# First hand-synchronised kernel for a pre-norm layer: additive attention by folded weights, top-2 routing, and shared and routed experts

A Trainium2 kernel in raw Bass, reviewed for correctness before it was run.

## The reference

~~~python
import numpy as np
import jax
import jax.numpy as jnp
def _softmax(x, axis=-1):
    return jax.nn.softmax(x, axis=axis)
def _gelu(x):
    return jax.nn.gelu(x, approximate=True)
def _silu(x):
    return jax.nn.silu(x)
def _sigmoid(x):
    return jax.nn.sigmoid(x)
def _layernorm(x, axis=-1, eps=1e-05):
    m = jnp.mean(x, axis=axis, keepdims=True)
    v = jnp.var(x, axis=axis, keepdims=True)
    return (x - m) / jnp.sqrt(v + eps)
def _scatter_add(tgt, idx, src, axis=0):
    return tgt.at[idx].add(src)
def _segment_sum(src, seg, n):
    return jax.ops.segment_sum(src, seg, n)
kernel_name = 'mk_seq_preln_d1_jaxref_r4_123956'
def setup_inputs(seed: int=0):
    np.random.seed(seed)
    _w = jnp.asarray
    def _L0_attn_setup():
        import jax, jax.numpy as jnp
        import numpy as np
        B, S, D, H = (4, 1024, 256, 16)
        DH = D // H
        key = jax.random.key(seed)
        ks = jax.random.split(key, 6)
        std = 0.02
        return {'hidden_states': jax.random.normal(ks[0], (B, S, D), jnp.float32), 'Wq': jax.random.normal(ks[1], (D, D), jnp.float32) * std, 'bq': jnp.zeros((D,), jnp.float32), 'Wqa': jax.random.normal(ks[2], (D, H), jnp.float32) * std, 'bqa': jnp.zeros((H,), jnp.float32), 'Wk': jax.random.normal(ks[3], (D, D), jnp.float32) * std, 'bk': jnp.zeros((D,), jnp.float32), 'Wka': jax.random.normal(ks[4], (D, H), jnp.float32) * std, 'bka': jnp.zeros((H,), jnp.float32), 'Wt': jax.random.normal(ks[5], (D, D), jnp.float32) * std, 'bt': jnp.zeros((D,), jnp.float32)}
    _L0_attn_in = _L0_attn_setup()
    def _L0_ffn_setup():
        import jax, jax.numpy as jnp
        import numpy as np
        D, H, O, E, TOPK = (256, 1024, 256, 8, 2)
        B, S = (4, 256)
        key = jax.random.key(seed)
        ks = jax.random.split(key, 12)
        std = 0.02
        return {'hidden_states': jax.random.normal(ks[0], (B, S, D), dtype=jnp.float32), 'norm_weight': jnp.ones((D,), dtype=jnp.float32), 'router_w': jax.random.normal(ks[1], (E, D), dtype=jnp.float32) * std, 'sw1': jax.random.normal(ks[2], (D, H), dtype=jnp.float32) * (1.0 / np.sqrt(D)), 'sb1': jnp.zeros((H,), dtype=jnp.float32), 'sw2': jax.random.normal(ks[3], (H, O), dtype=jnp.float32) * (1.0 / np.sqrt(H)), 'sb2': jnp.zeros((O,), dtype=jnp.float32), 'ew1': jax.random.normal(ks[4], (E, D, H), dtype=jnp.float32) * (1.0 / np.sqrt(D)), 'eb1': jnp.zeros((E, H), dtype=jnp.float32), 'ew2': jax.random.normal(ks[5], (E, H, O), dtype=jnp.float32) * (1.0 / np.sqrt(H)), 'eb2': jnp.zeros((E, O), dtype=jnp.float32)}
    _L0_ffn_in = _L0_ffn_setup()
    _d = {'L0_attn_hidden_states': _L0_attn_in['hidden_states'], 'L0_attn_Wq': _L0_attn_in['Wq'], 'L0_attn_bq': _L0_attn_in['bq'], 'L0_attn_Wqa': _L0_attn_in['Wqa'], 'L0_attn_bqa': _L0_attn_in['bqa'], 'L0_attn_Wk': _L0_attn_in['Wk'], 'L0_attn_bk': _L0_attn_in['bk'], 'L0_attn_Wka': _L0_attn_in['Wka'], 'L0_attn_bka': _L0_attn_in['bka'], 'L0_attn_Wt': _L0_attn_in['Wt'], 'L0_attn_bt': _L0_attn_in['bt'], 'L0_ffn_norm_weight': _L0_ffn_in['norm_weight'], 'L0_ffn_router_w': _L0_ffn_in['router_w'], 'L0_ffn_sw1': _L0_ffn_in['sw1'], 'L0_ffn_sb1': _L0_ffn_in['sb1'], 'L0_ffn_sw2': _L0_ffn_in['sw2'], 'L0_ffn_sb2': _L0_ffn_in['sb2'], 'L0_ffn_ew1': _L0_ffn_in['ew1'], 'L0_ffn_eb1': _L0_ffn_in['eb1'], 'L0_ffn_ew2': _L0_ffn_in['ew2'], 'L0_ffn_eb2': _L0_ffn_in['eb2']}
    _x0 = _d['L0_attn_hidden_states']
    _d['L0_attn_hidden_states'] = jax.random.normal(jax.random.fold_in(jax.random.key(seed), 1), (2, 2048, 256), dtype=_x0.dtype)
    del _x0
    return _d
def reference(L0_attn_hidden_states, L0_attn_Wq, L0_attn_bq, L0_attn_Wqa, L0_attn_bqa, L0_attn_Wk, L0_attn_bk, L0_attn_Wka, L0_attn_bka, L0_attn_Wt, L0_attn_bt, L0_ffn_norm_weight, L0_ffn_router_w, L0_ffn_sw1, L0_ffn_sb1, L0_ffn_sw2, L0_ffn_sb2, L0_ffn_ew1, L0_ffn_eb1, L0_ffn_ew2, L0_ffn_eb2):
    def _L0_attn_ref(hidden_states, Wq, bq, Wqa, bqa, Wk, bk, Wka, bka, Wt, bt):
        import jax, jax.numpy as jnp
        import numpy as np
        B, S, D, H = (4, 1024, 256, 16)
        DH = D // H
        b, s, dm = hidden_states.shape
        h = bqa.shape[0]
        dh = dm // h
        scale = 1.0 / np.sqrt(dh)
        mixed_q = hidden_states @ Wq + bq
        mixed_k = hidden_states @ Wk + bk
        q_score = (mixed_q @ Wqa + bqa) * scale
        q_w = jax.nn.softmax(q_score, axis=1)
        pooled_q = jnp.einsum('bsh,bshd->bhd', q_w, mixed_q.reshape(b, s, h, dh))
        pooled_q = pooled_q.reshape(b, 1, dm)
        mixed_qk = mixed_k * pooled_q
        k_score = (mixed_qk @ Wka + bka) * scale
        k_w = jax.nn.softmax(k_score, axis=1)
        pooled_k = jnp.einsum('bsh,bshd->bhd', k_w, mixed_qk.reshape(b, s, h, dh))
        wv = pooled_k[:, None, :, :] * mixed_q.reshape(b, s, h, dh)
        wv = wv.reshape(b, s, dm)
        return wv @ Wt + bt + mixed_q
    def _L0_ffn_ref(hidden_states, norm_weight, router_w, sw1, sb1, sw2, sb2, ew1, eb1, ew2, eb2):
        import jax, jax.numpy as jnp
        import numpy as np
        D, H, O, E, TOPK = (256, 1024, 256, 8, 2)
        B, S = (4, 256)
        b, s, d = hidden_states.shape
        var = jnp.mean(jnp.square(hidden_states), axis=-1, keepdims=True)
        normed = hidden_states * jax.lax.rsqrt(var + 1e-08) * norm_weight
        shared = jnp.maximum(normed @ sw1 + sb1, 0.0) @ sw2 + sb2
        flat = normed.reshape(-1, d)
        T = flat.shape[0]
        probs = jax.nn.sigmoid(flat @ router_w.T)
        scores, idx = jax.lax.top_k(probs, TOPK)
        w = scores / (jnp.sum(scores, axis=-1, keepdims=True) + 1e-06)
        comb = jnp.zeros((T, E), dtype=flat.dtype)
        comb = comb.at[jnp.arange(T)[:, None], idx].add(w)
        h = jnp.maximum(jnp.einsum('td,edh->teh', flat, ew1) + eb1[None, :, :], 0.0)
        eo = jnp.einsum('teh,eho->teo', h, ew2) + eb2[None, :, :]
        routed = jnp.einsum('teo,te->to', eo, comb)
        return shared + routed.reshape(b, s, -1)
    x = L0_attn_hidden_states
    x = x + _L0_attn_ref(_layernorm(x, axis=-1), L0_attn_Wq, L0_attn_bq, L0_attn_Wqa, L0_attn_bqa, L0_attn_Wk, L0_attn_bk, L0_attn_Wka, L0_attn_bka, L0_attn_Wt, L0_attn_bt)
    x = x + _L0_ffn_ref(_layernorm(x, axis=-1), L0_ffn_norm_weight, L0_ffn_router_w, L0_ffn_sw1, L0_ffn_sb1, L0_ffn_sw2, L0_ffn_sb2, L0_ffn_ew1, L0_ffn_eb1, L0_ffn_ew2, L0_ffn_eb2)
    return x
_drawn_inputs = setup_inputs
def setup_inputs(seed=0):
    import zlib
    import numpy as np
    out = dict(_drawn_inputs(seed))
    spreads = {'L0_attn_bq': (0.0, 0.1),
     'L0_attn_bqa': (0.0, 2.0),
     'L0_attn_bk': (0.0, 0.624),
     'L0_attn_bka': (0.0, 2.0),
     'L0_attn_bt': (0.0, 0.1),
     'L0_ffn_norm_weight': (1.0, 0.2),
     'L0_ffn_sb1': (0.0, 0.1),
     'L0_ffn_sb2': (0.0, 0.1),
     'L0_ffn_eb1': (0.0, 0.1),
     'L0_ffn_eb2': (0.0, 0.1)}
    factors = {'L0_attn_Wqa': 47.661, 'L0_attn_Wk': 25.165, 'L0_attn_Wka': 33.281, 'L0_attn_Wt': 5.296}
    for name, (base, spread) in spreads.items():
        noise = np.random.default_rng([zlib.crc32(name.encode()), seed]).standard_normal(out[name].shape)
        drawn = base * np.exp(spread * noise) if base else spread * noise
        out[name] = jnp.asarray(drawn.astype(out[name].dtype))
    for name, factor in factors.items():
        out[name] = (out[name] * factor).astype(out[name].dtype)
    return out
~~~

## The kernel

A first version; none has passed the check yet.

The kernel computes the whole layer in fp32 with explicit semaphores on all five engines. Attention is folded: scores come from `Wq·Wqa`, tokens are pooled before projection, and the output becomes one matrix per sample, `Wq(diag(pk)Wt + I)`. Routing ranks tokens with triangular matmuls and scans, scatters rows into 256-row expert blocks in DRAM, and runs 39 blocks with double-buffered weights. The first sample's shared expert covers the scatter and the second sample's covers the gather; gathered rows are then combined in `x_sb`.

~~~python
from contextlib import ExitStack
import numpy as np
import concourse.bass as bass
from concourse import mybir
ALU = mybir.AluOpType
ACT = mybir.ActivationFunctionType
F32 = mybir.dt.float32
I32 = mybir.dt.int32
U32 = mybir.dt.uint32
X = mybir.AxisListType.X
P = 128
D, KD = 256, 2
H, MH = 1024, 8
E = 8
NH = 16
B, S = 2, 2048
T = B * S
NT = T // P
CH = 8
NC = NT // CH
BLK = 256
NB = (2 * T - E) // BLK + E
NBP = NB + 1
SH = S // BLK
W2 = KD * H
WROW = 2 * W2
EPS_LN, EPS_RMS, EPS_W = 1e-5, 1e-8, 1e-6
SCALE = float(D // NH) ** -0.5
MAXT = S * B // BLK
C_ID, C_TRI, C_ONE = 0, P, 2 * P
C_EYE = 3 * P
C_HM = C_EYE + KD * D
C_SEL = C_HM + KD * NH
C_IOTA = C_SEL + 2 * NH
C_SCAN = C_IOTA + NT * E
C_THR = C_SCAN + E * NT
C_BLK = C_THR + E * MAXT
C_HALF = C_BLK + NBP * E
C_ALL = C_HALF + NT
A_WQ, A_WK, A_WT = 0, KD * D, 2 * KD * D
A_WQT, A_WKT = 3 * KD * D, 4 * KD * D
A_WQA = 5 * KD * D
A_WKA = A_WQA + KD * 32
A_BQ = A_WKA + KD * 32
A_BK = A_BQ + KD
A_NW = A_BK + KD
A_RW = A_NW + KD
A_BQA = A_RW + KD * E
A_BKA = A_BQA + 1
A_ALL = A_BKA + 1
def build(nc, x, consts, attn, bt, wpack, b1pack, b2pack, out):
    with ExitStack() as ctx:
        def sb(name, shape, dt=F32):
            return ctx.enter_context(nc.sbuf_tensor(name, shape, dt))
        def ps(name, shape):
            return ctx.enter_context(nc.psum_tensor(name, shape, F32))
        def sem(name):
            return ctx.enter_context(nc.semaphore(name))
        xs = nc.dram_tensor("expert_in", [NB * BLK, D], F32).ap()
        ys = nc.dram_tensor("expert_out", [NB * BLK, D], F32).ap()
        x_sb = sb("x_sb", [P, NT, D])
        z_sb = sb("z_sb", [P, NT, D])
        xT = sb("xT", [P, KD, T])
        cst = sb("cst", [P, C_ALL])
        att = sb("att", [P, A_ALL])
        bt_bc = sb("bt_bc", [P, D])
        cbc = sb("cbc", [P, B, D])
        bqrep = sb("bqrep", [P, KD, P])
        stats = sb("stats", [P, NT, 6])
        ssum = sb("ssum", [P, NT])
        sdif = sb("sdif", [P, NT])
        sm2 = sb("sm2", [P, NT])
        mean = sb("mean", [P, NT])
        var = sb("var", [P, NT])
        vare = sb("vare", [P, NT])
        rstd = sb("rstd", [P, NT])
        rr = sb("rr", [P, NT])
        rr2 = sb("rr2", [P, NT])
        rr3 = sb("rr3", [P, NT])
        zscale = sb("zscale", [P, NT])
        aq = sb("aq", [P, KD, 32])
        bk_ = sb("bk_", [P, KD, B * 32])
        gk = sb("gk", [P, KD, B, 32])
        prob = sb("prob", [64, S])
        eT = sb("eT", [P, S // P, B * NH])
        pool_sb = sb("pool_sb", [P, KD, B * NH])
        dtmp = sb("dtmp", [P, KD, B, NH])
        dred = sb("dred", [P, KD, B])
        pq = sb("pq", [P, KD, B])
        pk = sb("pk", [P, KD, B])
        small = sb("small", [64, 8])
        sel = sb("sel", [64, 2 * NH])
        fold = sb("fold", [P, 2, KD, B, D])
        gt, mt = fold[:, 0], fold[:, 1]
        pr = sb("pr", [P, NT, E])
        pr2 = sb("pr2", [P, NT, E])
        ra = sb("ra", [P, NT, E])
        oh1 = sb("oh1", [P, NT, E])
        oh2 = sb("oh2", [P, NT, E])
        oh = sb("oh", [P, NT, E])
        top = sb("top", [P, 8, NT])
        tot = sb("tot", [P, E, NT])
        inc = sb("inc", [P, E, NT])
        posm = sb("posm", [P, E, NT])
        blk = sb("blk", [P, 4, E])
        thr = sb("thr", [P, E, MAXT])
        bcmp = sb("bcmp", [P, NBP, E])
        eidf = sb("eidf", [P, NBP])
        eid = sb("eid", [P, NBP], I32)
        pos = sb("pos", [P, 2, NT], U32)
        w = sb("w", [P, 2, WROW])
        b1 = sb("b1", [P, 2, MH])
        b2 = sb("b2", [P, 2, D])
        xin = sb("xin", [P, 2, 2, D])
        xt = sb("xt", [P, 2, KD, BLK])
        hid = sb("hid", [P, MH, BLK])
        yo = sb("yo", [P, 2, 2, D])
        ring = fold[:].rearrange("p a k b d -> p (a k) b d")
        psT = ps("psT", [P, 2, 512])
        psU = ps("psU", [P, 4, 512])
        psD = ps("psD", [P, 2, 512])
        ident = cst[:, C_ID:C_ID + P]
        tri = cst[:, C_TRI:C_TRI + P]
        ones = cst[:, C_ONE:C_ONE + P]
        iota = cst[:, C_IOTA:C_IOTA + NT * E].rearrange("p (t e) -> p t e", e=E)
        wq = att[:, A_WQ:A_WQ + KD * D].rearrange("p (k n) -> p k n", k=KD)
        wk = att[:, A_WK:A_WK + KD * D].rearrange("p (k n) -> p k n", k=KD)
        wt = att[:, A_WT:A_WT + KD * D].rearrange("p (k n) -> p k n", k=KD)
        wqT = att[:, A_WQT:A_WQT + KD * D].rearrange("p (k n) -> p k n", k=KD)
        wkT = att[:, A_WKT:A_WKT + KD * D].rearrange("p (k n) -> p k n", k=KD)
        wqa = att[:, A_WQA:A_WQA + KD * 32].rearrange("p (k n) -> p k n", k=KD)
        wka = att[:, A_WKA:A_WKA + KD * 32].rearrange("p (k n) -> p k n", k=KD)
        rwT = att[:, A_RW:A_RW + KD * E].rearrange("p (k n) -> p k n", k=KD)
        hm = cst[:, C_HM:C_HM + KD * NH].rearrange("p (k h) -> p k h", k=KD)
        eye = cst[:, C_EYE:C_EYE + KD * D].rearrange("p (k n) -> p k n", k=KD)
        logits = psD[:, 0, 0:NT * E]
        x_rows = x.rearrange("b (t p) d -> p (b t) d", p=P)
        out_rows = out.rearrange("b (t p) d -> p (b t) d", p=P)
        xs_rows = xs.rearrange("(n p) d -> p n d", p=P)
        ys_rows = ys.rearrange("(n p) d -> p n d", p=P)
        xs_zero = xs.rearrange("(p n) d -> p (n d)", p=P)
        ZW = NB * BLK * D // P
        x_loaded = [sem(f"x_loaded{c}") for c in range(NC)]
        cst_loaded, att_loaded, bt_loaded = sem("cst_loaded"), sem("att_loaded"), sem("bt_loaded")
        w_loaded = [sem("w_loaded0"), sem("w_loaded1")]
        b2_loaded = [sem("b2_loaded0"), sem("b2_loaded1")]
        xin_loaded = [sem("xin_loaded0"), sem("xin_loaded1")]
        y_stored = [sem("y_stored0"), sem("y_stored1")]
        zero_made, zero_filled = sem("zero_made"), sem("zero_filled")
        dve_step, pool_step = sem("dve_step"), sem("pool_step")
        var_ready, rstd_ready = sem("var_ready"), sem("rstd_ready")
        xn_ready, xnT_ps, xnT_ready = sem("xn_ready"), sem("xnT_ps"), sem("xnT_ready")
        fold_ps, fold_sb = sem("fold_ps"), sem("fold_sb")
        score_ps, bias_ready, prob_ready = sem("score_ps"), sem("bias_ready"), sem("prob_ready")
        sel_ready, probT_ps, probT_ready = sem("sel_ready"), sem("probT_ps"), sem("probT_ready")
        pooled_ps, pooled_sb = sem("pooled_ps"), sem("pooled_sb")
        headed_ps, headed_sb = sem("headed_ps"), sem("headed_sb")
        mix_ready, m_ps, m_ready, cbc_ready = sem("mix_ready"), sem("m_ps"), sem("m_ready"), sem("cbc_ready")
        xc_ready, proj_ps, x1_ready = sem("xc_ready"), sem("proj_ps"), sem("x1_ready")
        var2_ready, zscale_ready = sem("var2_ready"), sem("zscale_ready")
        z_ready, zT_ps, zT_ready = sem("z_ready"), sem("zT_ps"), sem("zT_ready")
        logits_ps, el_ready, onehot_ready = sem("logits_ps"), sem("el_ready"), sem("onehot_ready")
        rank_ps, routed = sem("rank_ps"), sem("routed")
        scattered = sem("scattered")
        up_ps, hid_ready, down_done, out_done = sem("up_ps"), sem("hid_ready"), sem("down_done"), sem("out_done")
        blkT_ps, blkT_ready = sem("blkT_ps"), sem("blkT_ready")
        bias_added = sem("bias_added")
        gathered = [sem(f"gathered{r}") for r in range(4)]
        combined, out_stored = sem("combined"), sem("out_stored")
        block = ctx.enter_context(nc.Block())
        @block.sync
        def _(sp):
            for c in range(NC):
                sp.dma_start(x_sb[:, c * CH:(c + 1) * CH, :],
                             x_rows[:, c * CH:(c + 1) * CH, :]).then_inc(x_loaded[c], 16)
            sp.dma_start(w[:, 1, :], wpack[E]).then_inc(w_loaded[1], 16)
            sp.dma_start(b1[:, 1, :], b1pack[E]).then_inc(w_loaded[1], 16)
            sp.dma_start(b2[:, 1, :], b2pack[E:E + 1, :].to_broadcast([P, D])).then_inc(b2_loaded[1], 16)
            sp.wait_ge(zero_made, 1)
            flat = hid[:].rearrange("p m n -> p (m n)")
            done = 0
            while done < ZW:
                n = min(MH * BLK, ZW - done)
                sp.dma_start(xs_zero[:, done:done + n], flat[:, 0:n]).then_inc(zero_filled, 16)
                done += n
            def weights(j, s):
                e = sp.value_load(eid[0:1, bass.ds(j, 1)], min_val=0, max_val=E - 1)
                sp.dma_start(w[:, s, :], wpack[bass.ds(e, 1)].rearrange("a p n -> (a p) n")).then_inc(w_loaded[s], 16)
                sp.dma_start(b1[:, s, :], b1pack[bass.ds(e, 1)].rearrange("a p n -> (a p) n")).then_inc(w_loaded[s], 16)
                return e
            def rows(j, s):
                sp.dma_start(xin[:, s, :, :], xs_rows[:, bass.ds(2 * j, 2), :]).then_inc(xin_loaded[s], 16)
            def second_bias(e, s):
                sp.dma_start(b2[:, s, :], b2pack[bass.ds(e, 1), :].to_broadcast([P, D])).then_inc(b2_loaded[s], 16)
            def store(j, s):
                sp.dma_start(ys_rows[:, bass.ds(2 * j, 2), :], yo[:, s, :, :]).then_inc(y_stored[s], 16)
            sp.wait_ge(routed, 1)
            e0 = weights(0, 0)
            second_bias(e0, 0)
            sp.wait_ge(scattered, 16 * 2 * NT)
            rows(0, 0)
            rows(1, 1)
            sp.wait_ge(down_done, SH)
            e1 = weights(1, 1)
            sp.wait_ge(bias_added, SH)
            second_bias(e1, 1)
            def step(j, s):
                sp.wait_ge(down_done, SH - 1 + j)
                e = weights(j, s)
                rows(j, s)
                sp.wait_ge(out_done, SH - 1 + j)
                second_bias(e, s)
                store(j - 2, s)
            with sp.Fori(0, (NB - 3) // 2) as i:
                step(2 * i + 2, 0)
                step(2 * i + 3, 1)
            step(NB - 1, 0)
            sp.wait_ge(down_done, SH + NB - 1)
            sp.dma_start(w[:, 1, :], wpack[E]).then_inc(w_loaded[1], 16)
            sp.dma_start(b1[:, 1, :], b1pack[E]).then_inc(w_loaded[1], 16)
            sp.wait_ge(out_done, SH + NB - 1)
            sp.dma_start(b2[:, 1, :], b2pack[E:E + 1, :].to_broadcast([P, D])).then_inc(b2_loaded[1], 16)
            store(NB - 2, 1)
            sp.wait_ge(out_done, SH + NB)
            store(NB - 1, 0)
            with sp.Fori(0, SH) as i:
                for b in range(B):
                    sp.wait_ge(combined, 4 * i + 2 * b + 2)
                    sp.dma_start(out_rows[:, bass.ds(2 * i + b * (NT // B), 2), :],
                                 x_sb[:, bass.ds(2 * i + b * (NT // B), 2), :]).then_inc(out_stored, 16)
            sp.wait_ge(out_stored, 16 * 2 * SH)
        @block.gpsimd
        def _(pool):
            nc.gpsimd.memset(hid[:], 0.0).then_inc(zero_made, 1)
            count = [0]
            def link(ins):
                count[0] += 1
                ins.then_inc(pool_step, 1)
                pool.wait_ge(pool_step, count[0])
            half = cst[:, C_HALF:C_HALF + CH]
            pool.wait_ge(cst_loaded, 16)
            for c in range(NC):
                a, z = c * CH, (c + 1) * CH
                pool.wait_ge(var_ready, c + 1)
                nc.gpsimd.tensor_tensor(rstd[:, a:z], vare[:, a:z], half, ALU.pow).then_inc(rstd_ready, 1)
            pool.wait_ge(cbc_ready, 1)
            pool.wait_ge(xn_ready, NT)
            for t in range(NT):
                nc.gpsimd.tensor_tensor(x_sb[:, t, :], x_sb[:, t, :], cbc[:, t // (NT // B), :],
                                        ALU.add).then_inc(xc_ready, 1)
            for c in range(NC):
                a, z = c * CH, (c + 1) * CH
                pool.wait_ge(var2_ready, c + 1)
                link(nc.gpsimd.tensor_tensor(rr[:, a:z], vare[:, a:z], half, ALU.pow))
                link(nc.gpsimd.tensor_tensor(rr2[:, a:z], rr[:, a:z], rr[:, a:z], ALU.mult))
                link(nc.gpsimd.tensor_tensor(rr2[:, a:z], rr2[:, a:z], var[:, a:z], ALU.mult))
                link(nc.gpsimd.tensor_scalar(rr2[:, a:z], rr2[:, a:z], EPS_RMS, None, ALU.add))
                link(nc.gpsimd.tensor_tensor(rr3[:, a:z], rr2[:, a:z], half, ALU.pow))
                nc.gpsimd.tensor_tensor(zscale[:, a:z], rr3[:, a:z], rr[:, a:z], ALU.mult).then_inc(zscale_ready, 1)
            pool.wait_ge(zero_filled, 16 * (-(-ZW // (MH * BLK))))
            pool.wait_ge(routed, 1)
            for t in range(NT):
                for k in range(2):
                    nc.gpsimd.indirect_dma_start(
                        xs, bass.IndirectOffsetOnAxis(pos[:, k, t:t + 1], 0), z_sb[:, t, :], None
                    ).then_inc(scattered, 16)
            pool.wait_ge(y_stored[0], 16 * ((NB + 1) // 2))
            pool.wait_ge(y_stored[1], 16 * (NB // 2))
            for n in range(NT):
                i, q = divmod(n, 4)
                t = 2 * i + q % 2 + (q // 2) * (NT // B)
                if n >= 4:
                    pool.wait_ge(combined, n - 3)
                for k in range(2):
                    nc.gpsimd.indirect_dma_start(
                        ring[:, q, k, :], None, ys, bass.IndirectOffsetOnAxis(pos[:, k, t:t + 1], 0)
                    ).then_inc(gathered[q], 16)
        @block.tensor
        def _(pe):
            mm = nc.tensor.matmul
            pe.wait_ge(att_loaded, 16)
            pe.wait_ge(cst_loaded, 16)
            for k in range(KD):
                for n in range(KD):
                    mm(psD[:, 1, 32 * k:32 * k + 32], wqT[:, n, k * P:(k + 1) * P], wqa[:, n, :],
                       start=(n == 0), stop=(n == KD - 1))
            for b in range(B):
                for n in range(KD):
                    last = mm(psD[32 * b:32 * b + 32, 1, 64:65], wqa[:, n, :], att[:, A_BQ + n:A_BQ + n + 1],
                              start=(n == 0), stop=(n == KD - 1))
            last.then_inc(fold_ps, 1)
            for q in range(NT // 2):
                pe.wait_ge(xn_ready, 2 * q + 2)
                if q >= 2:
                    pe.wait_ge(xnT_ready, q - 1)
                for tt in range(2):
                    for k in range(KD):
                        last = nc.tensor.transpose(psT[:, q % 2, k * 256 + tt * P:k * 256 + (tt + 1) * P],
                                                   z_sb[:, 2 * q + tt, k * P:(k + 1) * P], ident)
                last.then_inc(xnT_ps, 1)
            def scores(lhs):
                for g in range(4):
                    for b in range(B):
                        for k in range(KD):
                            last = mm(psU[32 * b:32 * b + 32, g, :], lhs(k, b),
                                      xT[:, k, b * S + g * 512:b * S + (g + 1) * 512],
                                      start=(k == 0), stop=(k == KD - 1))
                last.then_inc(score_ps, 1)
            def pool_tokens(r):
                pe.wait_ge(prob_ready, r + 1)
                pe.wait_ge(sel_ready, r + 1)
                for i in range(S // P):
                    last = mm(psD[:, 0, 32 * i:32 * i + 32], prob[:, i * P:(i + 1) * P], sel[:, :],
                              start=True, stop=True)
                last.then_inc(probT_ps, 1)
                pe.wait_ge(probT_ready, r + 1)
                for k in range(KD):
                    for b in range(B):
                        o = 128 + k * B * NH + b * NH
                        for i in range(S // P):
                            last = mm(psD[:, 1, o:o + NH], z_sb[:, b * (S // P) + i, k * P:(k + 1) * P],
                                      eT[:, i, b * NH:(b + 1) * NH], start=(i == 0), stop=(i == S // P - 1))
                last.then_inc(pooled_ps, 1)
                pe.wait_ge(pooled_sb, r + 1)
                wmat = (wq, wk)[r]
                for n in range(KD):
                    for k in range(KD):
                        last = mm(psD[:, 1, 256 + 32 * n:288 + 32 * n], wmat[:, k, n * P:(n + 1) * P],
                                  pool_sb[:, k, :], start=(k == 0), stop=(k == KD - 1))
                last.then_inc(headed_ps, 1)
            pe.wait_ge(fold_sb, 1)
            pe.wait_ge(xnT_ready, NT // 2)
            scores(lambda k, b: aq[:, k, :])
            pool_tokens(0)
            pe.wait_ge(headed_sb, 1)
            for k in range(KD):
                for n in range(KD):
                    mm(psD[:, 1, 64 * k:64 * k + 64], wkT[:, n, k * P:(k + 1) * P],
                       gk[:, n, :, :].rearrange("p b h -> p (b h)"), start=(n == 0), stop=(n == KD - 1))
            for b in range(B):
                for n in range(KD):
                    last = mm(psD[32 * b:32 * b + 32, 1, 384:385], gk[:, n, b, :], att[:, A_BK + n:A_BK + n + 1],
                              start=(n == 0), stop=(n == KD - 1))
            last.then_inc(fold_ps, 1)
            pe.wait_ge(fold_sb, 2)
            scores(lambda k, b: bk_[:, k, 32 * b:32 * b + 32])
            pool_tokens(1)
            pe.wait_ge(mix_ready, 1)
            for b in range(B):
                for k in range(KD):
                    for n in range(KD):
                        mm(psT[:, b, k * D:(k + 1) * D], wqT[:, n, k * P:(k + 1) * P], gt[:, n, b, :],
                           start=(n == 0), stop=(n == KD - 1))
                for n in range(KD):
                    last = mm(psD[:, 1, b * D:(b + 1) * D], bqrep[:, n, :], gt[:, n, b, :],
                              start=(n == 0), stop=(n == KD - 1))
            last.then_inc(m_ps, 1)
            pe.wait_ge(m_ready, 1)
            def project(q):
                if q >= 4:
                    pe.wait_ge(x1_ready, q - 3)
                for tt in range(2):
                    t = 2 * q + tt
                    for k in range(KD):
                        last = mm(psU[:, q % 4, tt * D:(tt + 1) * D], xT[:, k, t * P:(t + 1) * P],
                                  mt[:, k, t // (NT // B), :], start=(k == 0), stop=(k == KD - 1))
                last.then_inc(proj_ps, 1)
            def turn_z(q):
                pe.wait_ge(z_ready, 2 * q + 2)
                if q >= 2:
                    pe.wait_ge(zT_ready, q - 1)
                for tt in range(2):
                    for k in range(KD):
                        last = nc.tensor.transpose(psT[:, q % 2, k * 256 + tt * P:k * 256 + (tt + 1) * P],
                                                   z_sb[:, 2 * q + tt, k * P:(k + 1) * P], ident)
                last.then_inc(zT_ps, 1)
            def router(q):
                pe.wait_ge(zT_ready, q + 1)
                for t in (2 * q, 2 * q + 1):
                    for k in range(KD):
                        last = mm(logits[:, t * E:(t + 1) * E], xT[:, k, t * P:(t + 1) * P], rwT[:, k, :],
                                  start=(k == 0), stop=(k == KD - 1))
                return last
            QC = CH // 2
            for c in range(NC + 1):
                if c < NC:
                    for q in range(c * QC, (c + 1) * QC):
                        project(q)
                if c >= 1:
                    for q in range((c - 1) * QC, c * QC):
                        turn_z(q)
                        if q >= 1:
                            router(q - 1)
            router(NT // 2 - 1).then_inc(logits_ps, 1)
            pe.wait_ge(onehot_ready, 1)
            ohf = oh[:].rearrange("p t e -> p (t e)")
            mm(psT[:, 0, 0:NT * E], tri, ohf, start=True, stop=True)
            mm(psT[:, 0, NT * E:2 * NT * E], ones, ohf, start=True, stop=True).then_inc(rank_ps, 1)
            def up(s, moving):
                for m in range(MH):
                    for k in range(KD):
                        last = mm(psU[:, m // 2, (m % 2) * BLK:(m % 2 + 1) * BLK],
                                  w[:, s, k * H + m * P:k * H + (m + 1) * P], moving(k),
                                  start=(k == 0), stop=(k == KD - 1))
                    if m % 2:
                        last.then_inc(up_ps, 1)
            def down(g, s, bank, first=False):
                if not first:
                    pe.wait_ge(out_done, g - 1)
                for half in range(2):
                    for c in range(MH):
                        if half == 0:
                            pe.wait_ge(hid_ready, g * MH + c + 1)
                        last = mm(psD[:, bank, half * D:(half + 1) * D],
                                  hid[:, c, half * P:(half + 1) * P],
                                  w[:, s, W2 + c * D:W2 + (c + 1) * D], start=(c == 0), stop=(c == MH - 1))
                last.then_inc(down_done, 1)
            def shared(i, g, bank, first=False):
                up(1, lambda k: xT[:, k, bass.ds(i * BLK, BLK)])
                down(g, 1, bank, first)
            pe.wait_ge(w_loaded[1], 32)
            shared(0, 0, 0, True)
            shared(1, 1, 1, True)
            with pe.Fori(1, SH // 2) as i:
                shared(2 * i, 2 * i, 0)
                shared(2 * i + 1, 2 * i + 1, 1)
            def turn_block(j, s, uses):
                pe.wait_ge(xin_loaded[s], 16 * uses)
                for half in range(2):
                    for k in range(KD):
                        last = nc.tensor.transpose(psT[:, s, k * BLK + half * P:k * BLK + (half + 1) * P],
                                                   xin[:, s, half, k * P:(k + 1) * P], ident)
                last.then_inc(blkT_ps, 1)
            def expert(j, s, uses, next_uses):
                pe.wait_ge(blkT_ready, j + 1)
                pe.wait_ge(w_loaded[s], 32 * uses)
                up(s, lambda k: xt[:, s, k, :])
                if next_uses is not None:
                    turn_block(j + 1, 1 - s, next_uses)
                down(SH + j, s, s)
            turn_block(0, 0, 1)
            with pe.Fori(0, NB // 2) as i:
                expert(2 * i, 0, i + 1, i + 1)
                expert(2 * i + 1, 1, i + 2, i + 2)
            expert(NB - 1, 0, NB // 2 + 1, None)
            pe.wait_ge(w_loaded[1], 32 * (NB // 2 + 2))
            with pe.Fori(0, SH // 2) as i:
                shared(2 * i + SH, 2 * i + SH + NB, 1)
                shared(2 * i + SH + 1, 2 * i + SH + NB + 1, 0)
        @block.scalar
        def _(act):
            act.dma_start(att[:, :], attn).then_inc(att_loaded, 16)
            act.dma_start(cst[:, :], consts).then_inc(cst_loaded, 16)
            act.dma_start(bt_bc[:, :], bt.to_broadcast([P, D])).then_inc(bt_loaded, 16)
            copy = ACT.Copy
            for q in range(NT // 2):
                act.wait_ge(xnT_ps, q + 1)
                nc.scalar.activation(xT[:, :, q * 256:(q + 1) * 256],
                                     psT[:, q % 2, :].rearrange("p (k n) -> p k n", k=KD), copy).then_inc(xnT_ready, 1)
            for r in range(2):
                act.wait_ge(bias_ready, r + 1)
                nc.scalar.activation(prob[:, :], psU[0:64, :, :].rearrange("p g n -> p (g n)"), ACT.Exp,
                                     bias=small[:, 4:5], scale=SCALE,
                                     accum_out=small[:, 5:6]).then_inc(prob_ready, 1)
                act.wait_ge(probT_ps, r + 1)
                nc.scalar.activation(eT[:].rearrange("p i h -> p (i h)"), psD[:, 0, :], copy).then_inc(probT_ready, 1)
                act.wait_ge(pooled_ps, r + 1)
                nc.scalar.activation(pool_sb[:].rearrange("p k h -> p (k h)"), psD[:, 1, 128:192],
                                     copy).then_inc(pooled_sb, 1)
            act.wait_ge(m_ps, 1)
            for b in range(B):
                last = nc.scalar.activation(mt[:, :, b, :], psT[:, b, :].rearrange("p (k n) -> p k n", k=KD), copy)
            last.then_inc(m_ready, 1)
            for q in range(NT // 2):
                act.wait_ge(zT_ps, q + 1)
                for k in range(KD):
                    last = nc.scalar.activation(xT[:, k, q * 256:(q + 1) * 256], psT[:, q % 2, k * 256:(k + 1) * 256],
                                                copy, scale=att[:, A_NW + k:A_NW + k + 1])
                last.then_inc(zT_ready, 1)
            act.wait_ge(logits_ps, 1)
            nc.scalar.activation(pr[:].rearrange("p t e -> p (t e)"), logits, ACT.Exp, scale=-1.0).then_inc(el_ready, 1)
            def relus(g, s):
                for m in range(MH):
                    if m % 2 == 0:
                        act.wait_ge(up_ps, g * (MH // 2) + m // 2 + 1)
                    nc.scalar.activation(hid[:, m, :], psU[:, m // 2, (m % 2) * BLK:(m % 2 + 1) * BLK], ACT.Relu,
                                         bias=b1[:, s, m:m + 1]).then_inc(hid_ready, 1)
            def block_rows(j, s):
                act.wait_ge(blkT_ps, j + 1)
                for k in range(KD):
                    last = nc.scalar.activation(xt[:, s, k, :], psT[:, s, k * BLK:(k + 1) * BLK], copy,
                                                scale=att[:, A_NW + k:A_NW + k + 1])
                last.then_inc(blkT_ready, 1)
            act.wait_ge(zero_filled, 16 * (-(-ZW // (MH * BLK))))
            with act.Fori(0, SH) as i:
                relus(i, 1)
            block_rows(0, 0)
            with act.Fori(0, NB // 2) as i:
                relus(2 * i + SH, 0)
                block_rows(2 * i + 1, 1)
                relus(2 * i + SH + 1, 1)
                block_rows(2 * i + 2, 0)
            relus(SH + NB - 1, 0)
            with act.Fori(0, SH) as i:
                relus(i + SH + NB, 1)
        @block.vector
        def _(dve):
            count = [0]
            def link(ins):
                count[0] += 1
                ins.then_inc(dve_step, 1)
                dve.wait_ge(dve_step, count[0])
            V = nc.vector
            def moments(c, eps, ready):
                a, z = c * CH, (c + 1) * CH
                st = stats[:, a:z, :]
                V.tensor_tensor(ssum[:, a:z], st[:, :, 1], st[:, :, 4], ALU.add)
                V.tensor_tensor(sm2[:, a:z], st[:, :, 2], st[:, :, 5], ALU.add)
                link(V.tensor_tensor(sdif[:, a:z], st[:, :, 1], st[:, :, 4], ALU.subtract))
                V.tensor_scalar(mean[:, a:z], ssum[:, a:z], 0.5, None, ALU.mult)
                V.tensor_scalar(sm2[:, a:z], sm2[:, a:z], 1.0 / D, None, ALU.mult)
                link(V.scalar_tensor_tensor(sdif[:, a:z], sdif[:, a:z], 0.25, sdif[:, a:z], ALU.mult, ALU.mult))
                link(V.tensor_tensor(var[:, a:z], sdif[:, a:z], sm2[:, a:z], ALU.add))
                V.tensor_scalar(vare[:, a:z], var[:, a:z], eps, None, ALU.add).then_inc(ready, 1)
            def normalise(c):
                dve.wait_ge(rstd_ready, c + 1)
                for t in range(c * CH, (c + 1) * CH):
                    V.tensor_scalar(z_sb[:, t, :], x_sb[:, t, :], mean[:, t:t + 1], rstd[:, t:t + 1],
                                    ALU.subtract, ALU.mult).then_inc(xn_ready, 1)
            for c in range(NC):
                dve.wait_ge(x_loaded[c], 16)
                for t in range(c * CH, (c + 1) * CH):
                    last = V.bn_stats(stats[:, t, :], x_sb[:, t, :])
                link(last)
                moments(c, EPS_LN, var_ready)
                if c >= 1:
                    normalise(c - 1)
            dve.wait_ge(fold_ps, 1)
            V.tensor_copy(aq[:].rearrange("p k h -> p (k h)"), psD[:, 1, 0:64])
            V.tensor_tensor(small[:, 0:1], psD[0:64, 1, 64:65], att[0:64, A_BQA:A_BQA + 1],
                            ALU.add).then_inc(fold_sb, 1)
            normalise(NC - 1)
            dve.wait_ge(bt_loaded, 16)
            for n in range(KD):
                V.tensor_scalar(bqrep[:, n, :], ones, att[:, A_BQ + n:A_BQ + n + 1], None, ALU.mult)
            def softmax(r):
                dve.wait_ge(score_ps, r + 1)
                link(V.tensor_reduce(small[:, 1:2], psU[0:64, :, :].rearrange("p g n -> p (g n)"), X, ALU.max))
                link(V.tensor_tensor(small[:, 2:3], small[:, 1:2], small[:, 0:1], ALU.add))
                link(V.tensor_tensor(small[:, 3:4], small[:, 0:1], small[:, 2:3], ALU.subtract))
                V.tensor_scalar(small[:, 4:5], small[:, 3:4], SCALE, None, ALU.mult).then_inc(bias_ready, 1)
                dve.wait_ge(prob_ready, r + 1)
                link(V.reciprocal(small[:, 6:7], small[:, 5:6]))
                V.tensor_scalar(sel[:, :], cst[0:64, C_SEL:C_SEL + 2 * NH], small[:, 6:7], None,
                                ALU.mult).then_inc(sel_ready, 1)
            def heads(r):
                dve.wait_ge(headed_ps, r + 1)
                for n in range(KD):
                    src = psD[:, 1, 256 + 32 * n:288 + 32 * n].rearrange("p (b h) -> p b h", b=B)
                    last = V.tensor_tensor(dtmp[:, n, :, :], src, hm[:, n:n + 1, :].to_broadcast([P, B, NH]), ALU.mult)
                link(last)
                link(V.tensor_reduce(dred[:], dtmp[:], X, ALU.add))
            softmax(0)
            heads(0)
            for n in range(KD):
                last = V.tensor_scalar(pq[:, n, :], dred[:, n, :], att[:, A_BQ + n:A_BQ + n + 1], None, ALU.add)
            link(last)
            for n in range(KD):
                for b in range(B):
                    last = V.tensor_scalar(gk[:, n, b, :], wka[:, n, :], pq[:, n, b:b + 1], None, ALU.mult)
            last.then_inc(headed_sb, 1)
            dve.wait_ge(fold_ps, 2)
            V.tensor_copy(bk_[:].rearrange("p k h -> p (k h)"), psD[:, 1, 0:128])
            V.tensor_tensor(small[:, 0:1], psD[0:64, 1, 384:385], att[0:64, A_BKA:A_BKA + 1],
                            ALU.add).then_inc(fold_sb, 1)
            dve.wait_ge(fold_sb, 2)
            softmax(1)
            heads(1)
            for n in range(KD):
                last = V.tensor_scalar(dred[:, n, :], dred[:, n, :], att[:, A_BK + n:A_BK + n + 1], None, ALU.add)
            link(last)
            link(V.tensor_tensor(pk[:], dred[:], pq[:], ALU.mult))
            for n in range(KD):
                for b in range(B):
                    last = V.scalar_tensor_tensor(gt[:, n, b, :], wt[:, n, :], pk[:, n, b:b + 1], eye[:, n, :],
                                                  ALU.mult, ALU.add)
            last.then_inc(mix_ready, 1)
            dve.wait_ge(m_ps, 1)
            for b in range(B):
                last = V.tensor_tensor(cbc[:, b, :], psD[:, 1, b * D:(b + 1) * D], bt_bc[:, :], ALU.add)
            last.then_inc(cbc_ready, 1)
            QC = CH // 2
            for c in range(NC + 1):
                if c < NC:
                    for q in range(c * QC, (c + 1) * QC):
                        dve.wait_ge(proj_ps, q + 1)
                        dve.wait_ge(xc_ready, 2 * q + 2)
                        pair = x_sb[:, 2 * q:2 * q + 2, :]
                        V.tensor_tensor(pair, psU[:, q % 4, :].rearrange("p (t n) -> p t n", t=2), pair,
                                        ALU.add).then_inc(x1_ready, 1)
                        dve.wait_ge(x1_ready, q + 1)
                        for t in (2 * q, 2 * q + 1):
                            last = V.bn_stats(stats[:, t, :], x_sb[:, t, :])
                    link(last)
                    moments(c, EPS_LN, var2_ready)
                if c >= 1:
                    dve.wait_ge(zscale_ready, c)
                    for t in range((c - 1) * CH, c * CH):
                        V.tensor_scalar(z_sb[:, t, :], x_sb[:, t, :], mean[:, t:t + 1], zscale[:, t:t + 1],
                                        ALU.subtract, ALU.mult).then_inc(z_ready, 1)
            def over_e(ap):
                return ap.rearrange("p (t o) -> p t o", o=1).to_broadcast([P, NT, E])
            def flat(tensor):
                return tensor[:].rearrange("p t e -> p (t e)")
            dve.wait_ge(el_ready, 1)
            link(V.tensor_scalar(flat(pr), flat(pr), 1.0, None, ALU.add))
            link(V.reciprocal(flat(pr), flat(pr)))
            def best(src, row, onehot):
                link(V.tensor_reduce(top[:, row, :], src[:], X, ALU.max))
                link(V.tensor_tensor(ra[:], src[:], over_e(top[:, row, :]), ALU.is_equal))
                link(V.scalar_tensor_tensor(flat(ra), flat(ra), -float(E), iota.rearrange("p t e -> p (t e)"),
                                            ALU.mult, ALU.add))
                link(V.tensor_reduce(top[:, row + 1, :], ra[:], X, ALU.min))
                link(V.tensor_scalar(top[:, row + 1, :], top[:, row + 1, :], float(E), None, ALU.add))
                link(V.tensor_tensor(onehot[:], iota, over_e(top[:, row + 1, :]), ALU.is_equal))
            best(pr, 0, oh1)
            link(V.scalar_tensor_tensor(flat(pr2), flat(oh1), -2.0, flat(pr), ALU.mult, ALU.add))
            best(pr2, 2, oh2)
            V.tensor_tensor(flat(oh), flat(oh1), flat(oh2), ALU.add).then_inc(onehot_ready, 1)
            link(V.tensor_tensor(top[:, 4, :], top[:, 0, :], top[:, 2, :], ALU.add))
            link(V.tensor_scalar(top[:, 4, :], top[:, 4, :], EPS_W, None, ALU.add))
            link(V.reciprocal(top[:, 5, :], top[:, 4, :]))
            V.tensor_tensor(top[:, 6, :], top[:, 0, :], top[:, 5, :], ALU.mult)
            link(V.tensor_tensor(top[:, 7, :], top[:, 2, :], top[:, 5, :], ALU.mult))
            dve.wait_ge(rank_ps, 1)
            link(V.tensor_copy(tot[:], psT[:, 0, NT * E:2 * NT * E].rearrange("p (t e) -> p e t", e=E)))
            link(V.tensor_tensor_scan(inc[:].rearrange("p e t -> p (e t)"), cst[:, C_SCAN:C_SCAN + E * NT],
                                      tot[:].rearrange("p e t -> p (e t)"), 0.0, ALU.mult, ALU.add))
            link(V.tensor_tensor(thr[:], inc[:, :, NT - 1:NT].to_broadcast([P, E, MAXT]),
                                 cst[:, C_THR:C_THR + E * MAXT].rearrange("p (e m) -> p e m", e=E), ALU.is_gt))
            link(V.tensor_reduce(blk[:, 0, :], thr[:], X, ALU.add))
            link(V.tensor_tensor_scan(blk[:, 1, :], ones[:, 0:E], blk[:, 0, :], 0.0, ALU.mult, ALU.add))
            link(V.tensor_tensor(blk[:, 2, :], blk[:, 1, :], blk[:, 0, :], ALU.subtract))
            link(V.tensor_scalar(blk[:, 3, :], blk[:, 2, :], float(BLK), None, ALU.mult))
            link(V.tensor_tensor(posm[:], inc[:], tot[:], ALU.subtract))
            link(V.tensor_tensor(posm[:], posm[:], psT[:, 0, 0:NT * E].rearrange("p (t e) -> p e t", e=E), ALU.add))
            link(V.tensor_tensor(posm[:], posm[:],
                                 blk[:, 3, :].rearrange("p (e o) -> p e o", o=1).to_broadcast([P, E, NT]), ALU.add))
            for k, (onehot, prod) in enumerate(((oh1, ra), (oh2, pr2))):
                link(V.tensor_tensor(prod[:], onehot[:], posm[:].rearrange("p e t -> p t e"), ALU.mult))
                link(V.tensor_reduce(top[:, 4 + k, :], prod[:], X, ALU.add))
                V.tensor_copy(pos[:, k, :], top[:, 4 + k, :])
            link(V.tensor_tensor(bcmp[:], cst[:, C_BLK:C_BLK + NBP * E].rearrange("p (n e) -> p n e", e=E),
                                 blk[:, 1:2, :].to_broadcast([P, NBP, E]), ALU.is_ge))
            link(V.tensor_reduce(eidf[:], bcmp[:], X, ALU.add))
            link(V.tensor_scalar(eidf[:], eidf[:], float(E - 1), None, ALU.min))
            V.tensor_copy(eid[:], eidf[:]).then_inc(routed, 1)
            def shared_out(i, g, bank, base):
                dve.wait_ge(down_done, g + 1)
                pair = x_sb[:, bass.ds(2 * i + base, 2), :]
                V.tensor_tensor(pair, psD[:, bank, :].rearrange("p (t n) -> p t n", t=2), pair,
                                ALU.add).then_inc(out_done, 1)
                dve.wait_ge(out_done, g + 1)
                return V.tensor_tensor(pair, pair, b2[:, 1:2, :].to_broadcast([P, 2, D]), ALU.add)
            dve.wait_ge(b2_loaded[1], 16)
            with dve.Fori(0, SH // 2) as i:
                shared_out(2 * i, 2 * i, 0, 0).then_inc(bias_added, 1)
                shared_out(2 * i + 1, 2 * i + 1, 1, 0).then_inc(bias_added, 1)
            def expert_out(j, s, stored, loads):
                dve.wait_ge(down_done, SH + j + 1)
                if stored is not None:
                    dve.wait_ge(y_stored[s], 16 * stored)
                dve.wait_ge(b2_loaded[s], 16 * loads)
                V.tensor_tensor(yo[:, s, :, :], psD[:, s, :].rearrange("p (t n) -> p t n", t=2),
                                b2[:, s:s + 1, :].to_broadcast([P, 2, D]), ALU.add).then_inc(out_done, 1)
            expert_out(0, 0, None, 1)
            expert_out(1, 1, None, 2)
            with dve.Fori(1, NB // 2) as i:
                expert_out(2 * i, 0, i, i + 1)
                expert_out(2 * i + 1, 1, i, i + 2)
            expert_out(NB - 1, 0, NB // 2, NB // 2 + 1)
            def combine(t, q, i, n):
                dve.wait_ge(gathered[q], 32 * i + 32)
                row = x_sb[:, bass.ds(t, 1), :].rearrange("p a d -> p (a d)")
                link_c(V.scalar_tensor_tensor(row, ring[:, q, 0, :], top[:, 6, bass.ds(t, 1)], row,
                                              ALU.mult, ALU.add), n)
                V.scalar_tensor_tensor(row, ring[:, q, 1, :], top[:, 7, bass.ds(t, 1)], row,
                                       ALU.mult, ALU.add).then_inc(combined, 1)
            base = count[0]
            def link_c(ins, n):
                ins.then_inc(dve_step, 1)
                dve.wait_ge(dve_step, base + n + 1)
            dve.wait_ge(b2_loaded[1], 16 * (NB // 2 + 2))
            with dve.Fori(0, SH // 2) as ii:
                for h in range(2):
                    i = 2 * ii + h
                    combine(2 * i, 0, i, 5 * i)
                    combine(2 * i + 1, 1, i, 5 * i + 1)
                    link_c(shared_out(i, i + SH + NB, 1 - h, NT // B), 5 * i + 2)
                    combine(2 * i + NT // B, 2, i, 5 * i + 3)
                    combine(2 * i + 1 + NT // B, 3, i, 5 * i + 4)
def constants():
    c = np.zeros((P, C_ALL), np.float32)
    p = np.arange(P)
    c[:, C_ID:C_ID + P] = np.eye(P)
    c[:, C_TRI:C_TRI + P] = p[:, None] < p[None, :]
    c[:, C_ONE:C_ONE + P] = 1
    c[:, C_EYE:C_EYE + KD * D] = np.eye(D).reshape(KD, P, D).transpose(1, 0, 2).reshape(P, KD * D)
    feature = np.arange(KD)[None, :, None] * P + p[:, None, None]
    c[:, C_HM:C_HM + KD * NH] = (feature // (D // NH) == np.arange(NH)).reshape(P, KD * NH)
    for b in range(B):
        for h in range(NH):
            c[32 * b + h, C_SEL + NH * b + h] = 1
    c[:, C_IOTA:C_IOTA + NT * E] = np.tile(np.arange(E), NT)
    c[:, C_SCAN:C_SCAN + E * NT] = np.tile(np.arange(NT) > 0, E)
    c[:, C_THR:C_THR + E * MAXT] = np.tile(np.arange(MAXT) * BLK, E)
    c[:, C_BLK:C_BLK + NBP * E] = np.repeat(np.arange(NBP), E)
    c[:, C_HALF:C_HALF + NT] = -0.5
    return c
def rows_first(m):
    return np.ascontiguousarray(m.reshape(KD, P, -1).transpose(1, 0, 2).reshape(P, -1))
def kernel(**inputs):
    import concourse.bacc as bacc
    from concourse.bass_utils import run_bass_kernel_spmd
    a = {k: np.asarray(v) for k, v in inputs.items()}
    A, F = "L0_attn_", "L0_ffn_"
    heads = lambda m: np.concatenate([m, np.zeros((D, 32 - NH), np.float32)], 1)
    head_bias = lambda v: np.concatenate([v, np.zeros(16, np.float32)] * 2 + [np.zeros(64, np.float32)])[:, None]
    attn = np.concatenate([
        rows_first(a[A + "Wq"]), rows_first(a[A + "Wk"]), rows_first(a[A + "Wt"]),
        rows_first(a[A + "Wq"].T), rows_first(a[A + "Wk"].T),
        rows_first(heads(a[A + "Wqa"])), rows_first(heads(a[A + "Wka"])),
        rows_first(a[A + "bq"]), rows_first(a[A + "bk"]), rows_first(a[F + "norm_weight"]),
        rows_first(a[F + "router_w"].T), head_bias(a[A + "bqa"]), head_bias(a[A + "bka"])], 1)
    w1 = np.concatenate([a[F + "ew1"], a[F + "sw1"][None]])
    w2 = np.concatenate([a[F + "ew2"], a[F + "sw2"][None]])
    w1 = w1.reshape(E + 1, KD, P, H).transpose(0, 2, 1, 3).reshape(E + 1, P, W2)
    w2 = w2.reshape(E + 1, MH, P, D).transpose(0, 2, 1, 3).reshape(E + 1, P, W2)
    arrays = {
        "x": a[A + "hidden_states"],
        "consts": constants(),
        "attn": attn,
        "bt": a[A + "bt"][None],
        "wpack": np.concatenate([w1, w2], 2),
        "b1pack": np.concatenate([a[F + "eb1"], a[F + "sb1"][None]]).reshape(E + 1, MH, P).transpose(0, 2, 1),
        "b2pack": np.concatenate([a[F + "eb2"], a[F + "sb2"][None]]),
    }
    nc = bacc.Bacc("TRN2", target_bir_lowering=False, num_devices=1)
    feeds, args = {}, []
    for name, v in arrays.items():
        v = np.ascontiguousarray(v)
        feeds["in_" + name] = v
        args.append(nc.dram_tensor("in_" + name, v.shape, mybir.dt.from_np(v.dtype), kind="ExternalInput").ap())
    out = nc.dram_tensor("out", (B, S, D), F32, kind="ExternalOutput").ap()
    build(nc, *args, out)
    return run_bass_kernel_spmd(nc, [feeds], core_ids=[0]).results[0]["out"]
~~~

## The check

The check is the build for the chip, then a run in the instruction-level simulator with its race detector on. The run must end, and the outputs must be finite and agree with the reference within bounds. The ways it can end:

A. it passes
B. a data race: two accesses to the same memory (SBUF, PSUM or DRAM) that nothing orders, a PSUM bank conflict among them
C. a semaphore race: a wait that different increments can meet, or an increment or clear that is not ordered with a wait and can change what the wait sees
D. deadlock or hang: instructions wait on each other for ever, whether the build finds the cycle, the simulator stops, or the run times out
E. NaN or inf turns up in an output or on the way
F. wrong values: finite, but they differ from the reference by more than the check allows
G. a read of memory that was never written or still holds another tile's data, or an access out of bounds
H. the build refuses the kernel: no space, an operand or instruction that the hardware rules do not allow, or a check of the builder such as low-precision accumulation
I. the chip stops the program with an error

## The review, before the run

**Space.** The SBUF tensors add up to about 52,950 floats, or 211.8 kB per partition. The Trainium skill's SBUF page leaves about 208 KiB (212,992 B) on trn2, so they fit with roughly 1.2 kB spare. PSUM is 2+4+2 banks, exactly eight.

**PSUM.**
- `psT`: transposes wait `xnT_ready` or `zT_ready` at `q - 1`, which covers the copy of the same bank two steps back. The rank matmuls follow `zT_ready` 16. `turn_block(0)` is behind `scattered`, hence behind `routed` and the DVE reads.
- `psU`: `project` waits `x1_ready` at `q - 3` over four banks. `up` follows the previous `down`, which waited for all eight `hid_ready` counts.
- `psD`: block g uses bank g%2 throughout. The tail starts at g=47 in bank 1, and DVE's `1 - h` agrees. `out_done` at `g - 1` releases the bank.
- Accumulation groups sharing a bank run one after another, so a later `start` clears only the bits of finished groups. Rows 0–63 of `psU` and of the bias columns are all written before they are read.

**Counts.** NB=39, SH=8.
- `w_loaded[1]`: shared 1, odd experts 19, shared 1, giving 21 pairs; PE waits 32·21. `w_loaded[0]` has 20 pairs and the last wait is 32·20.
- `b2_loaded[1]` ends at 16·21, and `y_stored` at 16·20 and 16·19, matching Pool's waits.
- `down_done` at `SH - 1 + j` means expert j-2 is finished. That releases `w`, `b1` and `xin`; `out_done` at the same value releases `b2` and allows the store.
- Zero fill: 19,968/2,048 rounds up to 10 DMAs, and both waiters use 160.
- `dve_step` grows by five per trip of `i`, matching `5 * i` to `5 * i + 4`. `gathered[q]` grows by 32 per trip. Ring slot q is refilled after `combined` reaches `n - 3`.
- The two weight DMAs sharing a semaphore are always awaited at their full sum.

**Deadlock.** `expert(j)` needs `rows(j+1)`. That needs `down_done` for j-1 and the end of `step(j)`, which needs `out_done` for j-2. There is no cycle. The ACT order of `relus` and `block_rows` matches PE's up, turn, down.

**Same-engine dependences.** DVE and Pool chains are linked; unlinked neighbours write disjoint data and precede a linked instruction. The first `x_sb` bias add reaches `combine` through `bias_added`, the SP load and `b2_loaded`. ACT never waits `att_loaded`, but `zT_ps` carries it.

**Buffers reused.** `hid` is zero source, then activations, behind `zero_filled`. `fold` becomes `ring` after every `y_stored`. `xT` columns are overwritten only after x1 and z of that chunk.

**Indices and algebra.** The sum of ceil(n_e/256) is at most 39. Positions are exact in fp32 and distinct. Spare blocks clamp to expert 7 and read zeros. All of `ys` is stored before the gathers. The bn_stats merge, the RMS factor `rr·rr3`, `norm_weight` at transposition and the tie-breaking argmax agree with the reference.

**Doubtful places.**
- The 64 scatters to `xs` are mutually unordered. Their rows are disjoint, and SP waits for all 1,024 counts; they are safe unless the detector charges each one with the whole tensor. This deserves the least trust.
- `top[:, 6, bass.ds(t, 1)]` is a pointer scalar at a register-held offset, and `ALU.pow` on Pool must be accepted by the build.
- Top-2 near ties: a logit error around 2e-6 against a gap density near 10 gives about 0.1 expected flips over 4,096 tokens.

No suspicion led to a concrete fault.

A 57%, B 12%, C 4%, D 4%, E 1%, F 8%, G 2%, H 11%, I 1%

Forecast: A.

## The result

The version passed the check.

## Why

The pass shows that the build accepted the kernel, that the race detector found nothing to report, and that the values stayed within the bounds. No earlier try and no run with a part left out is shown. The orders below are therefore read from the code, and every slip named is not run.

**Expert slots.** `step(j, s)` opens with `sp.wait_ge(down_done, SH - 1 + j)`. That value is eight shared blocks plus experts 0 to j-2, so the last user of `w`, `b1` and `xin` slot s has finished. With `SH - 2 + j` the load could overwrite weights that block j-2 still multiplies with (not run).

`b2` and `yo` are touched by DVE, which `down_done` does not cover. The second wait, on `out_done` at the same value, covers both. The first odd-slot bias load has its own guard, `sp.wait_ge(bias_added, SH)`. It is needed because `shared_out` raises `out_done` after its first add and reads `b2` only in its second. Without it the load could race with the last shared add (not run).

**`hid`, held once.** `relus` of the next block must not overwrite `hid` while `down` reads it. No semaphore names this directly. ACT waits for `up_ps` of block g+1, and PE issues that `up` after `down(g)`. Matmuls complete in program order, so the wait implies that `down(g)` has finished. Moving `up` of the next block ahead of `down` would remove this order (not run).

**PSUM.** `down(g)` waits for `out_done` at `g - 1`, which counts blocks 0 to g-2, so the last reader of bank g%2 is done. The odd NB of 39 makes the tail start at g=47 in bank 1. PE passes `1` then `0`, and DVE passes `1 - h`. Passing `h` would add from the other bank (not run).

The Trainium skill's PSUM page says a first matmul clears the written-bits of its whole bank in the quadrants it touches. Groups here that share a bank and a quadrant run one after another, so no open sum loses its bits.

**DRAM buffers.** Scatters wait until all ten zero fills have landed. SP reads `xs` only after `sp.wait_ge(scattered, 16 * 2 * NT)`, which is 1,024. Gathers wait for 20 even and 19 odd stores of `ys`. The scatters are unordered among themselves, but the positions are distinct rows. The pass shows that the detector did not object to them; it does not show how finely it compares indirect destinations.

**Gather and combine.** Gather n uses slot n%4 and waits for `combined` at `n - 3`, so combine n-4 has finished. A wait at `n - 4` would let the gather overwrite rows being read (not run). Each trip of `i` adds five to `dve_step`, matching the offsets `5 * i` to `5 * i + 4`. Output stores wait for `4 * i + 2 * b + 2`, after both rows of the pair.

**Liveness.** `expert(j)` turns block j+1 before `down(j)`. From block 2 on its rows are loaded in `step(j + 1)`, which needs experts up to j-1 only; `rows(0, 0)` and `rows(1, 1)` come before any expert. So this prefetch does not wait on itself.

**Values.** Padded head rows have zero weights and zero bias, so all 64 score rows are written and finite. The selector drops them. Spare expert blocks read zeros, because `xs` was filled first.

**Not settled.** The run does not show which waits are redundant, how close any routing decision came to a tie, or whether other inputs would pass. The SBUF sum of about 211.8 kB is a hand count; the accepted build shows only that it fits.

## On a chip

A simulator pass leaves open the timing on silicon and the rounding of the chip's matmuls and activations, which could turn a near tie in the top-2 choice. The Trainium skill's ScalarE page reports a measured `exp` error of up to 165 ULP for inputs in [1,2), and the router probabilities go through `ACT.Exp`. Nothing shown is a chip run.

## The review in hindsight

The forecast was right. Much of its support came from counting the semaphores with NB=39 and SH=8 instead of trusting the formulas: 21 pairs on `w_loaded[1]`, 20 and 19 stores on `y_stored`, and bank 1 for the tail at g=47. The deadlock paragraph also followed an arrangement that could close a cycle, the transposition of block j+1 before `down(j)`.

The places it doubted brought no failure: unordered scatters to disjoint rows, the pointer scalar at a register-held offset, `ALU.pow` on Pool, and the near ties.

There is a gap. The review says "`hid` is zero source, then activations, behind `zero_filled`" and stops there. `hid` has one buffer that is rewritten for every block, and the review never says what keeps `relus(g + 1)` off it while `down(g)` reads. Its `psU` line does note that `up` follows the previous `down`, but does not apply this to `hid`. The order exists, through PE program order and `up_ps`, but it is implicit and should have been closed by a line. The two `xt` slots and the final stores of `x_sb` were likewise not traced.

## What to carry to other kernels

In a hand-synchronised pipeline, write each wait value as a count of finished blocks and compare it with the last user of the slot, including the first trips, the odd last block and the tail. When a semaphore is raised partway through an engine's work on a block, check the operands read afterwards; here the first odd-slot load of `b2` waits for `bias_added`, because `out_done` is raised before `b2` is read. For a buffer held once, find what orders its next write after its last read; where part of that is program order on one engine, check that completion follows it, and note that a later reordering of two calls can remove it without touching any wait.
